# A change to a kernel

A Trainium2 kernel in raw Bass. Each change is traced through the code before it is run; then its result is given, and at the end why.

## The inputs

From the reference program:

~~~python
kernel_name = 'mk_hybrid_d1_jaxref_r4_fc7ed8'
~~~

The reference program's inputs, by name, type and shape:

~~~text
L0_attn_a_query: float32 [2, 1024, 512]
L0_attn_a_Wq: float32 [512, 512]
L0_attn_a_Wk: float32 [512, 512]
L0_attn_a_Wv: float32 [512, 512]
L0_attn_a_Wout: float32 [512, 512]
L0_attn_a_lambda_q1: float32 [16]
L0_attn_a_lambda_k1: float32 [16]
L0_attn_a_lambda_q2: float32 [16]
L0_attn_a_lambda_k2: float32 [16]
L0_attn_a_rms_weight: float32 [32]
L0_attn_b_ln_w: float32 [512]
L0_attn_b_ln_b: float32 [512]
L0_attn_b_W_in: float32 [512, 1536]
L0_attn_b_b_in: float32 [1536]
L0_attn_b_W_out: float32 [512, 512]
L0_attn_b_b_out: float32 [512]
L0_ffn_router_w: float32 [8, 512]
L0_ffn_down_w: float32 [8, 16, 512]
L0_ffn_up_w: float32 [8, 512, 16]
~~~

## The kernel

This version passes the check below. Parts that the changes do not touch are left out, as marked.

~~~python
from contextlib import ExitStack
import numpy as np
import concourse.bass as bass
from concourse import mybir
F32 = mybir.dt.float32
BF16 = mybir.dt.bfloat16
ALU = mybir.AluOpType
ACT = mybir.ActivationFunctionType
AX = mybir.AxisListType
B, T, E = 2, 1024, 512
P = 128
NT = B * T // P
TB = T // P
KC = E // P
H = 16
D = E // H // 2
GH = 4
G = H // GH
NP = 2 * GH
HALF = T // 2
NX, IX = 8, 16
NROPE = E // 2
EPS = 1e-5
# ... lines 24 to 27 left out
ROWS = PIECES + 3
class Step:
    def __init__(self, reg, c, stride, least=0):
        self.reg, self.c, self.stride, self.least = reg, c, stride, least
    def back(self, n):
        return Step(self.reg, self.c - n, self.stride, self.least)
    def exists(self, n):
        return self.reg is not None or 0 <= self.c < n
    def times(self, per, add=0):
        if self.reg is None:
            return self.c * per + add
        return self.reg * (self.stride * per) + (self.c * per + add)
    def reused(self, n):
        return self.reg is not None or self.c >= n
    @property
    def slot(self):
        return self.c % self.stride
    def round(self, per, add=0):
        if self.reg is None:
            return (self.c // self.stride) * per + add
        return self.reg * per + ((self.c // self.stride) * per + add)
    def past(self, n):
        if self.reg is None:
            return self.c - n >= 0
        assert self.stride * self.least + self.c >= n, (self.c, n)
        return True
# ... lines 54 to 62 left out
def wait_alone(eng, sem, value, mark):
    eng.wait_ge(sem, value)
    if not isinstance(value, int):
        eng.sem_inc(mark, 1)
class Chain:
    def __init__(self, eng, sem, step, per, mark=None):
        self.eng, self.sem, self.step, self.per, self.n, self.mark = eng, sem, step, per, 0, mark
    def link(self, ins):
        self.n += 1
        ins.then_inc(self.sem, 1)
        value = self.step.times(self.per, self.n)
        if self.mark:
            wait_alone(self.eng, self.sem, value, self.mark)
        else:
            self.eng.wait_ge(self.sem, value)
    def end(self):
        assert self.n == self.per, (self.n, self.per)
# ... lines 80 to 104 left out
    tri = (np.arange(NX)[None, :] < np.arange(NX)[:, None]).astype(f).reshape(1, NX * NX)
    tri = np.broadcast_to(tri, (P, NX * NX)).copy()
    which = np.zeros((P, NT, B), f)
# ... lines 108 to 114 left out
    x_tiles = a["query"].rearrange("b (n p) e -> (b n) p e", p=P)
# ... lines 116 to 119 left out
    att_scr = nc.dram_tensor("att_scratch", (B * G, P, T), F32, kind="Internal").ap()
# ... lines 121 to 139 left out
def normalise(nc, a, x_tiles, v_scr, ident, xnT):
    R = 4
    with ExitStack() as ctx:
        def sb(name, shape, dt=F32):
            return ctx.enter_context(nc.sbuf_tensor(name, shape, dt))
        def sem(name):
            return ctx.enter_context(nc.semaphore(name))
        mark_sp, mark_pool, mark_dve = (sem(f"n_mark_{e}") for e in ("sp", "pool", "dve"))
# ... lines 148 to 156 left out
        tp = [ctx.enter_context(nc.psum_tensor(f"n_tp{i}", [P, E], F32)) for i in range(R)]
        vp = [ctx.enter_context(nc.psum_tensor(f"n_vp{i}", [P, E], F32)) for i in range(R)]
        s_const, s_mhalf, s_var = sem("n_const"), sem("n_mhalf"), sem("n_var")
        s_x = [sem(f"n_x{i}") for i in range(R)]
        s_stat, s_agg, s_rstd, s_xn = sem("n_stat"), sem("n_agg"), sem("n_rstd"), sem("n_xn")
        s_tp, s_xt, s_big, s_vp, s_v = sem("n_tp"), sem("n_xt"), sem("n_big"), sem("n_vp"), sem("n_v")
# ... lines 163 to 276 left out
NSLOT = 3
NPROB = 4
def attention(nc, a, v_scr, piece_scr, shift_scr, att_scr, ident, xnT):
    NG = B * G
    RU, PU = rows_units(), prob_units()
# ... lines 282 to 285 left out
    with ExitStack() as ctx:
        def sb(name, shape, dt=F32):
            return ctx.enter_context(nc.sbuf_tensor(name, shape, dt))
        def sem(name):
            return ctx.enter_context(nc.semaphore(name))
        mark_sp, mark_pool, mark_dve = (sem(f"a_mark_{e}") for e in ("sp", "pool", "dve"))
# ... lines 292 to 318 left out
        sq = sb("sq", [P, T])
        rs = sb("rs", [P, HALF])
        newton = sb("newton", [P, HALF])
        score = [ctx.enter_context(nc.psum_tensor(f"score{i}", [P, 2, HALF], F32)) for i in range(NSLOT)]
        acc = ctx.enter_context(nc.psum_tensor("acc", [P, HALF], F32))
        misc = ctx.enter_context(nc.psum_tensor("misc", [P, HALF], F32))
        miscb = misc[:].bitcast(BF16)
        s_const, s_lam = sem("a_const"), sem("a_lam")
# ... lines 327 to 361 left out
        def batch(eng, g):
            if g.reg is None:
                return g.c // G
            return eng.snap(g.times(1)) // G
# ... lines 366 to 434 left out
        def _(pe):
# ... lines 436 to 440 left out
            def project(g, name, number):
                h, w = halves(name), int(name[0] == "k")
                pe.wait_ge(s_wg[g.slot], g.round(32, 32))
                take(number)
                base = batch(pe, g) * T + h * HALF
                for c in range(KC):
                    mm = nc.tensor.matmul(misc[:], wg[:, g.slot, c, w], xnT[:, c, bass.ds(base, HALF)],
                                          start=(c == 0), stop=(c == KC - 1))
                mm.then_inc(s_misc, 1)
            def lowpass(g, name, number):
# ... lines 451 to 457 left out
                elif name[0] == "l":
# ... lines 459 to 464 left out
                    for n, (j, col, t0, cnt) in enumerate(win):
                        mm = nc.tensor.matmul(misc[:, t0:t0 + cnt], onat[:, j], near[:, col:col + cnt], start=False,
                                              stop=True, skip_group_check=True)
                else:
                    pe.wait_ge(s_sq, g.times(2, h + 1))
                    mm = nc.tensor.matmul(misc[:], headsum[:], sq[:, h * HALF:(h + 1) * HALF], start=True, stop=True)
                mm.then_inc(s_misc, 1)
            def shifts(g, name, number):
# ... lines 473 to 475 left out
                for i in range(SH):
                    mm = nc.tensor.transpose(miscb[0:3 * NP, i * P:(i + 1) * P],
# ... lines 478 to 485 left out
            def rows(g, n):
# ... lines 487 to 490 left out
                for k in range(cnt):
                    for c0 in range(0, width, HALF):
# ... lines 493 to 495 left out
                        mm = nc.tensor.matmul(score[slot][:, bank, 0:w],
                                              qst[0:PIECES, g.slot, pair + k, i * P:(i + 1) * P],
                                              kst[0:PIECES, g.slot, pair + k, c0:c0 + w], start=True, stop=True)
                        if diag:
                            mm = nc.tensor.matmul(score[slot][:, bank, w - P:w], identb[:], mask_s[:],
                                                  start=False, stop=True, skip_group_check=True)
                mm.then_inc(s_slot, 1)
            def probs(g, m):
                h, j, which, head = PU[m]
# ... lines 505 to 508 left out
                for k in range(2):
                    pair = 2 * (head + k) + which
                    diag = j >= 4 * h
                    mm = nc.tensor.matmul(score[slot][:, k, t0:HALF], kst[0:ROWS, g.slot, pair, j * P:(j + 1) * P],
                                          qst[0:ROWS, g.slot, pair, h * HALF + t0:(h + 1) * HALF],
                                          start=True, stop=True)
                    if diag:
                        mm = nc.tensor.matmul(score[slot][:, k, t0:t0 + P], identb[:], mask_t[:],
                                              start=False, stop=True, skip_group_check=True)
                mm.then_inc(s_slot, 1)
            def values(g, m):
                h, j, which, _ = PU[m]
# ... lines 521 to 526 left out
                for head in range(GH):
                    pslot = (m - 1 + head // 2) % NPROB
                    v = (vg, vn)[which]
                    mm = nc.tensor.matmul(acc[head * 32:head * 32 + 32, t0:HALF],
# ... lines 531 to 567 left out
        def _(dve):
# ... lines 569 to 577 left out
            def project(g, name, number):
                h, w = halves(name), int(name[0] == "k")
                cols = slice(h * HALF, (h + 1) * HALF)
                dve.wait_ge(s_misc, number)
                if g.past(1):
                    dve.wait_ge(s_cosm, g.times(2, w - 1))
                nc.vector.tensor_scalar(raw[:, w, cols], misc[:], (1.0, float(D) ** -0.5)[w], None, ALU.mult)\
                    .then_inc(s_mread, 1)
                if h == 1:
                    wait_alone(dve, s_mread, number, mark_dve)
                    if g.past(1):
                        wait_alone(dve, s_pc, g.times(2, w - 1), mark_dve)
                    nc.vector.stream_shuffle(swapped[:, w], raw[:, w], [i ^ 1 for i in range(32)])\
                        .then_inc(s_swap, 1)
            def lowpass(g, name, number):
# ... lines 593 to 595 left out
                if name[0] == "t":
                    dst, dstb = onat[:, 4 * h:4 * h + 4], onb[:, 4 * h:4 * h + 4]
                    src = misc[:].rearrange("p (j c) -> p j c", j=4)
# ... lines 599 to 635 left out
            def body(g):
                for n in range(NU):
# ... lines 638 to 641 left out
                    src = score[n % NSLOT]
# ... lines 643 to 668 left out
        def _(act):
# ... lines 670 to 684 left out
            def body(g):
                for n in range(NU):
# ... lines 687 to 693 left out
                    src = score[n % NSLOT]
                    for k in range(cnt):
                        s = src[:, k, 0:(i + 1) * P] if cnt == 2 else \
                            src[:].rearrange("p a b -> p (a b)")[:, 0:(i + 1) * P]
                        ins = nc.scalar.activation(s, s, ACT.Exp, bias=nmax[:, pair + k, i:i + 1],
                                                   accum_out=den[:, pair + k, i:i + 1])
# ... lines 700 to 703 left out
                for m in range(NQ):
                    h, j, which, head = PU[m]
# ... lines 706 to 715 left out
        def _(pool):
# ... lines 717 to 741 left out
            def squares(g, h):
# ... lines 743 to 746 left out
                nc.gpsimd.tensor_tensor(sq[:, cols], y[:, cols], y[:, cols], ALU.mult).then_inc(s_sq, 1)
            def normalised(g, h):
# ... lines 749 to 756 left out
                nc.gpsimd.tensor_tensor(y[:, cols], y[:, cols], newton[:], ALU.mult).then_inc(s_att, 1)
# ... lines 758 to 777 left out
R = 4
NH = NX * IX
NHL = NH + NX
class Experts:
    def __init__(self, nc, ctx, pre, w, mark_pool, mark_dve):
        def sb(name, shape, dt=F32):
            return ctx.enter_context(nc.sbuf_tensor(pre + name, shape, dt))
        def sem(name):
            return ctx.enter_context(nc.semaphore(pre + name))
        self.mark_pool, self.mark_dve = mark_pool, mark_dve
        self.nc, self.w = nc, w
        self.x, self.n1, self.x2 = sb("x", [P, R, E]), sb("n1", [P, 2, E]), sb("x2", [P, R, E])
        self.n1T = sb("n1T", [P, 2, E])
        self.st, self.mv, self.rstd = sb("st", [P, R, 6]), sb("mv", [P, R, 2]), sb("rstd", [P, R, 1])
        self.half = sb("half", [P, 1])
# ... lines 793 to 797 left out
        self.s_x, self.s_stat, self.s_var, self.s_rstd = sem("s_x"), sem("s_stat"), sem("s_var"), sem("s_rstd")
        self.s_half, self.s_n1, self.s_t1, self.s_n1T = sem("s_half"), sem("s_n1"), sem("s_t1"), sem("s_n1T")
        self.s_h, self.s_top, self.s_e, self.s_gate = sem("s_h"), sem("s_top"), sem("s_e"), sem("s_gate")
        self.s_ga, self.s_tg, self.s_gaT, self.s_u, self.s_x2 = (sem(n) for n in ("s_ga", "s_tg", "s_gaT", "s_u",
                                                                                 "s_x2"))
    def dve_stats(self, dve, t):
        dve.wait_ge(self.s_x, t.times(1, 1))
        self.nc.vector.bn_stats(self.st[:, t.slot], self.x[:, t.slot]).then_inc(self.s_stat, 1)
        wait_alone(dve, self.s_stat, t.times(2, 1), self.mark_dve)
        self.nc.vector.bn_aggr(self.mv[:, t.slot], self.st[:, t.slot]).then_inc(self.s_stat, 1)
    def dve_norm(self, dve, t):
        dve.wait_ge(self.s_rstd, t.times(1, 1))
        if t.past(2):
            dve.wait_ge(self.s_t1, t.times(1, -1))
        self.nc.vector.tensor_scalar(self.n1[:, t.c % 2], self.x[:, t.slot], self.mv[:, t.slot, 0:1],
                                     self.rstd[:, t.slot], ALU.subtract, ALU.mult).then_inc(self.s_n1, 1)
    def dve_top(self, dve, t, hl):
        dve.wait_ge(self.s_h, t.times(1, 1))
        if t.past(2):
            dve.wait_ge(self.s_e, t.times(2, -2))
        self.nc.vector.tensor_reduce(self.top[:, t.c % 2], hl[:, NH:NHL], AX.X, ALU.max, negate=True)\
            .then_inc(self.s_top, 1)
    def dve_gate(self, dve, t, hl):
        v, k = self.nc.vector, t.c % 2
        ch = Chain(dve, self.s_gate, t, 11)
# ... lines 823 to 828 left out
        ch.link(v.tensor_tensor(self.eq[:], self.eq[:], self.w["tri"][:], ALU.mult))
# ... lines 830 to 840 left out
        v.tensor_tensor(self.ga[:, k].rearrange("p (e i) -> p e i", e=NX),
                        self.e[:, k].rearrange("p (e i) -> p e i", e=NX),
                        self.gate[:].rearrange("p (e o) -> p e o", o=1).broadcast_to([P, NX, IX]), ALU.mult)\
            .then_inc(self.s_ga, 1)
        dve.wait_ge(self.s_ga, t.times(1, 1))
    def dve_sum(self, dve, t, bank):
        dve.wait_ge(self.s_u, t.times(1, 1))
        self.nc.vector.tensor_tensor(self.x2[:, t.slot], bank[:], self.x[:, t.slot], ALU.add).then_inc(self.s_x2, 1)
    def pool_start(self, pool):
        self.nc.gpsimd.memset(self.half[:], -0.5).then_inc(self.s_half, 1)
        pool.wait_ge(self.s_half, 1)
    def pool_rstd(self, pool, t):
# ... lines 853 to 856 left out
        g.tensor_scalar(self.rstd[:, t.slot], self.mv[:, t.slot, 1:2], EPS, None, ALU.add).then_inc(self.s_var, 1)
        wait_alone(pool, self.s_var, t.times(1, 1), self.mark_pool)
        g.tensor_tensor(self.rstd[:, t.slot], self.rstd[:, t.slot], self.half[:], ALU.pow).then_inc(self.s_rstd, 1)
# ... lines 860 to 864 left out
    def act_exps(self, act, t, hl):
        k = t.c % 2
        act.wait_ge(self.s_top, t.times(1, 1))
        if t.past(2):
            act.wait_ge(self.s_ga, t.times(1, -1))
        self.nc.scalar.activation(self.e[:, k], hl[:, 0:NH], ACT.Exp, scale=-1.0).then_inc(self.s_e, 1)
        self.nc.scalar.activation(self.we[:, k], hl[:, NH:NHL], ACT.Exp, bias=self.top[:, k],
                                  accum_out=self.tot[:, k]).then_inc(self.s_e, 1)
    def act_gaT(self, act, t, bank):
        act.wait_ge(self.s_tg, t.times(1, 1))
        if t.past(2):
            act.wait_ge(self.s_u, t.times(1, -1))
        self.nc.scalar.copy(self.gaT[:, t.c % 2], bank[:, 0:P]).then_inc(self.s_gaT, 1)
    def pe_turn(self, pe, t, bank):
        pe.wait_ge(self.s_n1, t.times(1, 1))
        for c in range(KC):
            mm = self.nc.tensor.transpose(bank[:, c * P:(c + 1) * P], self.n1[:, t.c % 2, c * P:(c + 1) * P],
                                          self.w["ident"][:])
        mm.then_inc(self.s_t1, 1)
    def pe_down(self, pe, t, hl):
        pe.wait_ge(self.s_n1T, t.times(1, 1))
        if t.past(1):
            pe.wait_ge(self.s_ga, t.times(1))
        for c in range(KC):
            mm = self.nc.tensor.matmul(hl[:, 0:NHL], self.n1T[:, t.c % 2, c * P:(c + 1) * P], self.w["down"][:, c],
                                       start=(c == 0), stop=(c == KC - 1))
        mm.then_inc(self.s_h, 1)
    def pe_turn_ga(self, pe, t, bank):
        pe.wait_ge(self.s_ga, t.times(1, 1))
        self.nc.tensor.transpose(bank[:, 0:P], self.ga[:, t.c % 2], self.w["ident"][:]).then_inc(self.s_tg, 1)
    def pe_up(self, pe, t, bank):
        pe.wait_ge(self.s_gaT, t.times(1, 1))
        if t.past(1):
            pe.wait_ge(self.s_x2, t.times(1))
        self.nc.tensor.matmul(bank[:], self.gaT[:, t.c % 2], self.w["up"][:], start=True, stop=True)\
            .then_inc(self.s_u, 1)
def middle(nc, a, x_tiles, att_scr, qt_scr, res_scr, w):
    with ExitStack() as ctx:
        def sb(name, shape, dt=F32):
            return ctx.enter_context(nc.sbuf_tensor("m_" + name, shape, dt))
        def sem(name):
            return ctx.enter_context(nc.semaphore("m_" + name))
        mark_sp, mark_pool, mark_dve = (sem(f"m_mark_{e}") for e in ("sp", "pool", "dve"))
        def bank(name):
            return ctx.enter_context(nc.psum_tensor("m_" + name, [P, E], F32))
        ident, wab, bout = w["ident"], w["wab"], w["bout"]
        ex = Experts(nc, ctx, "m_", w, mark_pool, mark_dve)
        wo = sb("wo", [P, KC, E])
        rms = sb("rms", [P, 1])
        win = sb("win", [P, KC, 3 * E])
        lnw, lnb, ones = sb("lnw", [P, KC]), sb("lnb", [P, KC]), sb("ones", [P, P])
        lnbb = sb("lnbb", [P, KC, P])
        bin_ = sb("bin", [P, 3 * E])
        wout = sb("wout", [P, KC, E])
        which = sb("which", [P, NT, B])
        aT = sb("aT", [P, 2, KC, P])
        xin = sb("xin", [P, 2, E])
        rope = sb("rope", [P, 2, 2, NROPE])
        st2, mv2 = sb("st2", [P, R, 6]), sb("mv2", [P, R, 2])
        r1, v2, r12 = sb("r1", [P, R, 1]), sb("v2", [P, R, 1]), sb("r12", [P, R, 1])
        n2, h2 = sb("n2", [P, 2, E]), sb("h2", [P, 2, E])
        hT = sb("hT", [P, 2, E])
        q, k, v = sb("q", [P, 2, E]), sb("k", [P, 2, E]), sb("v", [P, 2, E])
        sw, sq = sb("sw", [P, NROPE]), sb("sq", [P, E])
        ss, rinv = sb("ss", [P, 2, 1]), sb("rinv", [P, 2, 1])
        wr = sb("wr", [P, 2, B])
        qT = sb("qT", [P, 2, KC, P])
# ... lines 932 to 938 stand in the diff
        s_ss, s_rope, s_kv, s_qr, s_wr, s_acc, s_tq, s_qT = (sem(n) for n in ("ss", "rope", "kv", "qr", "wr", "acc",
                                                                             "tq", "qT"))
        s_res, s_tail, s_fold2, s_ropein, s_wrc, s_rrc = (sem(n) for n in ("res", "tail", "fold2", "ropein", "wrc",
                                                                          "rrc"))
# ... lines 943 to 949 stand in the diff
        def batch(eng, t):
            return t.c // TB if t.reg is None else eng.snap(t.times(1)) // TB
        def by2(t, per, add=0):
            if t.reg is None:
                return (t.c // 2) * per + add
# ... lines 955 to 1000 stand in the diff
                    pe.wait_ge(s_in[t.c % 2], by2(t, 32, 32))
                    if t.past(1):
                        pe.wait_ge(ex.s_x, t.times(1))
                    for c in range(KC):
                        mm = mmul(bw[:], aT[:, t.c % 2, c], wo[:, c], start=(c == 0), stop=(c == KC - 1))
                    mm.then_inc(s_w, 1)
                t = s.back(1)
                if t.exists(NT):
                    if t.past(4):
                        pe.wait_ge(s_qT, t.times(1, -3))
                    ex.pe_turn(pe, t, t0)
                t = s.back(3)
                if t.exists(NT):
                    pe.wait_ge(s_h2, t.times(1, 1))
                    if t.past(1):
                        pe.wait_ge(ex.s_gaT, t.times(1, 1))
# ... lines 1017 to 1034 stand in the diff
                    pe.wait_ge(s_wr, t.times(1, 1))
# ... lines 1036 to 1060 stand in the diff
                mm = nc.tensor.transpose(t1[:, c * B:(c + 1) * B], arow[:, c * P:(c + 1) * P], ident[0:B, 0:B])
            mm.then_inc(s_tail, 1)
        @block.vector
# ... lines 1064 to 1084 stand in the diff
                    dve.wait_ge(s_w, t.times(1, 1))
                    if t.past(R):
# ... lines 1087 to 1092 stand in the diff
                    dve.wait_ge(s_k, t.times(1, 1))
                    if t.past(2):
                        dve.wait_ge(s_acc, t.times(1, -1))
# ... lines 1096 to 1128 stand in the diff
                    if t.past(2):
                        dve.wait_ge(s_res, t.times(2, -2))
                        dve.wait_ge(s_t2, t.times(1, -1))
                    vec.tensor_scalar(n2[:, t.c % 2], ex.x2[:, t.slot], mv2[:, t.slot, 0:1], r1[:, t.slot],
# ... lines 1133 to 1138 stand in the diff
            dve.wait_ge(s_tail, 2)
            vec.tensor_copy(acol[:], t1[:, 0:KC * B].rearrange("p (c b) -> p c b", b=B)).then_inc(s_tail, 1)
            dve.wait_ge(s_tail, 3)
            for b in range(B):
                for c in range(KC):
                    vec.tensor_scalar(wab[:, b, c], wout[:, c], acol[:, c, b:b + 1], None, ALU.mult)\
                        .then_inc(s_tail, 1)
        @block.scalar
        def _(act):
            nc.scalar.preload_act_table_set("exp_and_others")
            def body(s):
                t = s.back(1)
                if t.exists(NT):
                    ex.act_n1T(act, t, t0)
                t = s.back(3)
                if t.exists(NT):
                    act.wait_ge(s_t2, t.times(1, 1))
# ... lines 1156 to 1161 stand in the diff
                    if t.reused(2):
                        act.wait_ge(s_qTd[t.c % 2], by2(t, 16))
                    nc.scalar.copy(qT[:, t.c % 2].rearrange("p c t -> p (c t)"), t0[:]).then_inc(s_qT, 1)
# ... lines 1165 to 1184 stand in the diff
        @block.gpsimd
        def _(pool):
            g = nc.gpsimd
            ex.pool_start(pool)
            def rotate(t, x, base):
                i = t.c % 2
                ch = Chain(pool, s_rope, t, 8, mark_pool)
# ... lines 1192 to 1195 left out
                sn = rope[:, i, 1].rearrange("p (n two) -> p n two", two=2)
                ch.link(g.tensor_tensor(swp[:, :, 0], pairs[:, :, 1], sn[:, :, 0], ALU.mult))
                ch.link(g.tensor_tensor(swp[:, :, 1], pairs[:, :, 0], sn[:, :, 1], ALU.mult))
                ch.link(g.tensor_tensor(left, left, rope[:, i, 0], ALU.mult))
                ch.link(g.tensor_tensor(left, left, sw[:], ALU.add))
            def body(s):
# ... lines 1202 to 1207 stand in the diff
                    pool.dma_start(rope[:, i], a["c_rope"].rearrange("(n p) (two e) -> n p two e", p=P, two=2)
                                   [bass.ds(modulo(pool, t), 1)].rearrange("n p two e -> p (n two) e"))\
                        .then_inc(s_ropein, 16)
                    wait_alone(pool, s_ropein, t.times(16, 16), mark_pool)
                    wait_alone(pool, s_ss, t.times(1, 1), mark_pool)
                    rotate(t, k, 0)
                    wait_alone(pool, s_qb, t.times(1, 1), mark_pool)
                    rotate(t, q, 4)
                    pool.sem_inc(s_qr, 1)
                    ch = Chain(pool, s_wrc, t, 1, mark_pool)
                    if t.past(2):
                        wait_alone(pool, s_acc, t.times(1, -1), mark_pool)
                    ch.link(g.tensor_tensor(rinv[:, i], ss[:, i], ex.half[:], ALU.pow))
                    g.tensor_tensor(wr[:, i], which[:, bass.ds(t.times(1), 1)].rearrange("p t b -> p (t b)"),
                                    rinv[:, i].broadcast_to([P, B]), ALU.mult).then_inc(s_wr, 1)
# ... lines 1223 to 1241 stand in the diff
                    g.tensor_tensor(res[:, t.slot], ex.x2[:, t.slot], n2[:, t.c % 2], ALU.add).then_inc(s_res, 1)
                    wait_alone(pool, s_res, t.times(2, 1), mark_pool)
                    g.tensor_tensor(res[:, t.slot], res[:, t.slot], bout[:], ALU.add).then_inc(s_res, 1)
# ... lines 1245 to 1251 stand in the diff
def last(nc, a, out_tiles, qt_scr, res_scr, w):
    with ExitStack() as ctx:
        def sb(name, shape, dt=F32):
            return ctx.enter_context(nc.sbuf_tensor("l_" + name, shape, dt))
        def sem(name):
            return ctx.enter_context(nc.semaphore("l_" + name))
        mark_sp, mark_pool, mark_dve = (sem(f"l_mark_{e}") for e in ("sp", "pool", "dve"))
        def bank(name):
            return ctx.enter_context(nc.psum_tensor("l_" + name, [P, E], F32))
        ex = Experts(nc, ctx, "l_", w, mark_pool, mark_dve)
        qT, res = sb("qT", [P, R, KC, P]), sb("res", [P, R, E])
        z = [bank("z0"), bank("z1")]
        t0, t1, hl, bu = bank("t0"), bank("t1"), bank("hl"), bank("bu")
        s_in = [sem(f"in{i}") for i in range(R)]
# ... lines 1266 to 1269 left out
        def _(sp):
            def body(t):
                if t.past(R):
                    sp.wait_ge(ex.s_x, t.times(1, 1 - R))
                sp.dma_start(qT[:, t.slot], qt_scr[bass.ds(t.times(1), 1)].rearrange("a p c t -> p (a c) t"))\
                    .then_inc(s_in[t.slot], 16)
                sp.dma_start(res[:, t.slot], res_scr[bass.ds(t.times(1), 1)].rearrange("a p e -> p (a e)"))\
                    .then_inc(s_in[t.slot], 16)
            steps(sp, NT, R, 2 * R, NT, body)
        @block.tensor
        def _(pe):
            def body(s):
                t = s
                if t.exists(NT):
                    pe.wait_ge(s_in[t.slot], t.round(32, 32))
                    if t.past(2):
                        pe.wait_ge(ex.s_x, t.times(1, -1))
                    b = t.c // TB if t.reg is None else pe.snap(t.times(1)) // TB
                    for c in range(KC):
                        rhs = w["wab"][:, bass.ds(b, 1), c].rearrange("p b e -> p (b e)")
                        mm = nc.tensor.matmul(z[t.c % 2][:], qT[:, t.slot, c], rhs, start=(c == 0), stop=(c == KC - 1))
                    mm.then_inc(s_z, 1)
# ... lines 1292 to 1297 left out
                if t.exists(NT):
                    if t.past(1):
                        pe.wait_ge(ex.s_gaT, t.times(1))
                    ex.pe_turn_ga(pe, t, t1)
                t = s.back(1)
                if t.exists(NT):
                    ex.pe_down(pe, t, hl)
                t = s.back(2)
                if t.exists(NT):
                    ex.pe_up(pe, t, bu)
            steps(pe, NT, R, 2 * R, NT + 2, body)
        @block.vector
        def _(dve):
            def body(s):
                t = s
                if t.exists(NT):
                    dve.wait_ge(s_z, t.times(1, 1))
                    if t.past(R):
                        dve.wait_ge(ex.s_x2, t.times(1, 1 - R))
                    nc.vector.tensor_tensor(ex.x[:, t.slot], z[t.c % 2][:], res[:, t.slot], ALU.add)\
                        .then_inc(ex.s_x, 1)
                    ex.dve_stats(dve, t)
                t = s.back(1)
                if t.exists(NT):
                    ex.dve_top(dve, t, hl)
                t = s.back(2)
                if t.exists(NT):
                    if t.reused(R):
                        dve.wait_ge(s_out[t.slot], t.round(16))
                    ex.dve_sum(dve, t, bu)
                t = s
                if t.exists(NT):
                    ex.dve_norm(dve, t)
                t = s.back(1)
                if t.exists(NT):
                    ex.dve_gate(dve, t, hl)
# ... lines 1334 to 1348 left out
        def _(pool):
            ex.pool_start(pool)
            def body(s):
# ... lines 1352 to 1355 left out
                if t.exists(NT):
                    wait_alone(pool, ex.s_x2, t.times(1, 1), mark_pool)
                    pool.dma_start(out_tiles[bass.ds(t.times(1), 1)].rearrange("a p e -> p (a e)"),
                                   ex.x2[:, t.slot]).then_inc(s_out[t.slot], 16)
# ... lines 1360 to 1388 left out
~~~

## The check

Each version is built for the chip and then run in the instruction-level simulator with its race detector on. The run must end, and the outputs must be finite and agree with the reference within bounds. A version can fail by a data race, a semaphore race, a deadlock, NaN or inf, wrong values, a read of memory that it has not written, or a refusal by the build. The simulator fills memory that was never written with NaN and refuses most reads of bytes that still belong to an earlier tile.

## Change 1, to the kernel above

~~~diff
--- before.py
+++ after.py
@@ -932,7 +932,7 @@
         arow = sb("arow", [B, E])
         acol = sb("acol", [P, KC, B])
         t0, t1, hl, bw, bu, b0, b1, ba = (bank(n) for n in ("t0", "t1", "hl", "bw", "bu", "b0", "b1", "ba"))
-        s_const, s_prep, s_bias, s_fold = sem("const"), sem("prep"), sem("bias"), sem("fold")
+        s_const, s_constb, s_prep, s_bias, s_fold = (sem(n) for n in ("const", "constb", "prep", "bias", "fold"))
         s_in = [sem(f"in{i}") for i in range(2)]
         s_w, s_st2, s_rr, s_n2, s_h2 = sem("w"), sem("st2"), sem("rr"), sem("n2"), sem("h2")
         s_t2, s_hT, s_q, s_k, s_v, s_kb, s_vb, s_qb = (sem(n) for n in ("t2", "hT", "q", "k", "v", "kb", "vb", "qb"))
@@ -943,7 +943,7 @@
         res = sb("res", [P, R, E])
         s_resd = [sem(f"resd{i}") for i in range(R)]
         s_qTd = [sem(f"qTd{i}") for i in range(2)]
-        NCONST = 13 + GH
+        NCONST, NCONSTB = 6 + GH, 6 + KC
         block = ctx.enter_context(nc.Block())
         def modulo(eng, t):
             return t.c % TB if t.reg is None else eng.snap(t.times(1)) % TB
@@ -955,46 +955,52 @@
             return t.reg * (t.stride // 2 * per) + ((t.c // 2) * per + add)
         @block.sync
         def _(sp):
+            def load_tile(t):
+                if t.past(2):
+                    wait_alone(sp, ex.s_x, t.times(1, -1), mark_sp)
+                time = modulo(sp, t)
+                b4 = batch(sp, t) * G
+                k_ = t.c % 2
+                sp.dma_start(aT[:, k_], att_scr[bass.ds(b4, G), :, bass.ds(time * P, P)]
+                             .rearrange("g p t -> p g t")).then_inc(s_in[k_], 16)
+                sp.dma_start(xin[:, k_], x_tiles[bass.ds(t.times(1), 1)].rearrange("a p e -> p (a e)"))\
+                    .then_inc(s_in[k_], 16)
             consts = [(wo[:], a["Wout"].rearrange("(c p) n -> p c n", p=P)),
-                      (win[:], a["W_in"].rearrange("(c p) n -> p c n", p=P)),
-                      (lnw[:], a["ln_w"].rearrange("(c p) -> p c", p=P)),
-                      (lnb[:], a["ln_b"].rearrange("(c p) -> p c", p=P)),
-                      (bin_[:], a["b_in"].rearrange("(o n) -> o n", o=1).broadcast_to([P, 3 * E])),
-                      (bout[:], a["b_out"].rearrange("(o n) -> o n", o=1).broadcast_to([P, E])),
-                      (wout[:], a["W_out"].rearrange("(c p) n -> p c n", p=P)),
-                      (which[:], a["c_which"].rearrange("p (t b) -> p t b", b=B)),
                       (ident[:], a["c_ident"]),
-                      (w["tri"][:], a["c_tri"].rearrange("p (e f) -> p e f", e=NX)),
                       (w["down"][:, :, 0:NH], a["down_w"].rearrange("(c p) e i -> p c (e i)", p=P)),
                       (w["down"][:, :, NH:NHL], a["router_w"].rearrange("(c p) e -> p c e", p=P)),
+                      (w["tri"][:], a["c_tri"].rearrange("p (e f) -> p e f", e=NX)),
                       (w["up"][:], a["up_w"].rearrange("e i h -> (e i) h"))]
             consts += [(rms[n * 2 * D:(n + 1) * 2 * D], a["rms_weight"].rearrange("(p o) -> p o", o=1))
                        for n in range(GH)]
-            assert len(consts) == NCONST
+            later = [(bout[:], a["b_out"].rearrange("(o n) -> o n", o=1).broadcast_to([P, E])),
+                     (which[:], a["c_which"].rearrange("p (t b) -> p t b", b=B)),
+                     (lnw[:], a["ln_w"].rearrange("(c p) -> p c", p=P)),
+                     (lnb[:], a["ln_b"].rearrange("(c p) -> p c", p=P)),
+                     (bin_[:], a["b_in"].rearrange("(o n) -> o n", o=1).broadcast_to([P, 3 * E]))]
+            later += [(win[:, c], a["W_in"].rearrange("(c p) n -> c p n", p=P)[c]) for c in range(KC)]
+            later += [(wout[:], a["W_out"].rearrange("(c p) n -> p c n", p=P))]
+            assert (len(consts), len(later)) == (NCONST, NCONSTB)
             for dst, src in consts:
                 sp.dma_start(dst, src, allow_slow_non_contiguous=True).then_inc(s_const, 16)
+            load_tile(Step(None, 0, R))
+            load_tile(Step(None, 1, R))
+            for dst, src in later:
+                sp.dma_start(dst, src, allow_slow_non_contiguous=True).then_inc(s_constb, 16)
             def body(t):
-                if t.exists(NT):
-                    if t.past(2):
-                        wait_alone(sp, ex.s_x, t.times(1, -1), mark_sp)
-                    time = modulo(sp, t)
-                    b4 = batch(sp, t) * G
-                    k_ = t.c % 2
-                    sp.dma_start(aT[:, k_], att_scr[bass.ds(b4, G), :, bass.ds(time * P, P)]
-                                 .rearrange("g p t -> p g t")).then_inc(s_in[k_], 16)
-                    sp.dma_start(xin[:, k_], x_tiles[bass.ds(t.times(1), 1)].rearrange("a p e -> p (a e)"))\
-                        .then_inc(s_in[k_], 16)
+                if t.reg is not None or t.c >= 2:
+                    load_tile(t)
             steps(sp, NT, R, 2 * R, NT, body)
         @block.tensor
         def _(pe):
             mmul = nc.tensor.matmul
             pe.wait_ge(s_const, 16 * NCONST)
-            pe.wait_ge(s_prep, 1)
-            for n, b in enumerate((b0, b1, bw)):
+            pe.wait_ge(s_fold, KC)
+            def project(t, b, part, done):
                 for c in range(KC):
-                    mm = mmul(b[:], lnbb[:, c], win[:, c, n * E:(n + 1) * E], start=(c == 0), stop=(c == KC - 1))
-                mm.then_inc(s_bias, 1)
-            pe.wait_ge(s_fold, 4)
+                    mm = mmul(b[:], hT[:, t.c % 2, c * P:(c + 1) * P], win[:, c, part * E:(part + 1) * E],
+                              start=(c == 0), stop=(c == KC - 1))
+                mm.then_inc(done, 1)
             def body(s):
                 t = s
                 if t.exists(NT):
@@ -1017,18 +1023,43 @@
                     for c in range(KC):
                         mm = nc.tensor.transpose(t1[:, c * P:(c + 1) * P], h2[:, t.c % 2, c * P:(c + 1) * P], ident[:])
                     mm.then_inc(s_t2, 1)
+                t = s.back(2)
+                if t.exists(NT):
+                    if s.back(3).exists(NT):
+                        pe.wait_ge(s_hT, s.back(3).times(1, 1))
+                    ex.pe_turn_ga(pe, t, t1)
+                t = s.back(1)
+                if t.exists(NT):
+                    ex.pe_down(pe, t, hl)
+                t = s.back(2)
+                if t.exists(NT):
+                    ex.pe_up(pe, t, bu)
+                if s.reg is None and s.c == 2:
+                    pe.wait_ge(s_constb, 16 * NCONSTB)
+                    pe.wait_ge(s_prep, 1)
+                    for n, b in enumerate((b0, b1, ba)):
+                        for c in range(KC):
+                            mm = mmul(b[:], lnbb[:, c], win[:, c, n * E:(n + 1) * E], start=(c == 0),
+                                      stop=(c == KC - 1))
+                        mm.then_inc(s_bias, 1)
+                if s.reg is None and s.c == 3:
+                    pe.wait_ge(s_fold2, 3 + KC)
+                t = s.back(3)
+                if t.exists(NT):
+                    pe.wait_ge(s_hT, t.times(1, 1))
+                    for n, (b, done) in enumerate(((b0, s_k), (b1, s_v))):
+                        if t.past(1):
+                            pe.wait_ge((s_qb, s_vb)[n], t.times(1))
+                        project(t, b, 1 + n, done)
                 t = s.back(4)
                 if t.exists(NT):
                     pe.wait_ge(s_qr, t.times(1, 1))
                     pe.wait_ge(ex.s_n1T, s.back(1).times(1, 1) if s.back(1).exists(NT) else NT)
+                    if t.past(1) and not s.back(1).exists(NT):
+                        pe.wait_ge(s_qT, t.times(1))
                     for c in range(KC):
                         mm = nc.tensor.transpose(t0[:, c * P:(c + 1) * P], q[:, t.c % 2, c * P:(c + 1) * P], ident[:])
                     mm.then_inc(s_tq, 1)
-                t = s.back(2)
-                if t.exists(NT):
-                    if s.back(3).exists(NT):
-                        pe.wait_ge(s_hT, s.back(3).times(1, 1))
-                    ex.pe_turn_ga(pe, t, t1)
                 t = s.back(4)
                 if t.exists(NT):
                     pe.wait_ge(s_kv, t.times(1, 1))
@@ -1036,25 +1067,10 @@
                     one = t.reg is None
                     mmul(ba[0:B, :], wr[:, t.c % 2], k[:, t.c % 2], start=(one and t.c == 0),
                          stop=(one and t.c == NT - 1)).then_inc(s_acc, 1)
-                t = s.back(1)
-                if t.exists(NT):
-                    ex.pe_down(pe, t, hl)
                 t = s.back(3)
                 if t.exists(NT):
-                    pe.wait_ge(s_hT, t.times(1, 1))
-                    for n, (b, done) in enumerate(((b0, s_k), (b1, s_v), (b0, s_q))):
-                        col = (1, 2, 0)[n] * E
-                        if n == 2:
-                            pe.wait_ge(s_kb, t.times(1, 1))
-                        elif t.past(1):
-                            pe.wait_ge((s_qb, s_vb)[n], t.times(1))
-                        for c in range(KC):
-                            mm = mmul(b[:], hT[:, t.c % 2, c * P:(c + 1) * P], win[:, c, col:col + E],
-                                      start=(c == 0), stop=(c == KC - 1))
-                        mm.then_inc(done, 1)
-                t = s.back(2)
-                if t.exists(NT):
-                    ex.pe_up(pe, t, bu)
+                    pe.wait_ge(s_kb, t.times(1, 1))
+                    project(t, b0, 0, s_q)
             steps(pe, NT, R, 2 * R, NT + 4, body)
             pe.wait_ge(s_tail, 1)
             for c in range(KC):
@@ -1064,21 +1080,9 @@
         def _(dve):
             vec = nc.vector
             dve.wait_ge(s_const, 16 * NCONST)
-            vec.tensor_copy(lnbb[:], lnb[:].rearrange("p (c o) -> p c o", o=1).broadcast_to([P, KC, P]))\
-                .then_inc(s_prep, 1)
             for c in range(KC):
                 vec.tensor_scalar(wo[:, c], wo[:, c], rms[:], 1.0 - LAMBDA_INIT, ALU.mult, ALU.mult)\
-                    .then_inc(s_fold2, 1)
-            dve.wait_ge(s_fold2, KC)
-            dve.sem_inc(s_fold, 1)
-            for n, b in enumerate((b0, b1, bw)):
-                dve.wait_ge(s_bias, n + 1)
-                vec.tensor_tensor(bin_[:, n * E:(n + 1) * E], bin_[:, n * E:(n + 1) * E], b[:], ALU.add)\
-                    .then_inc(s_fold2, 1)
-            for c in range(KC):
-                vec.tensor_scalar(win[:, c], win[:, c], lnw[:, c:c + 1], None, ALU.mult).then_inc(s_fold2, 1)
-            dve.wait_ge(s_fold2, 3 + 2 * KC)
-            dve.sem_inc(s_fold, 3)
+                    .then_inc(s_fold, 1)
             def body(s):
                 t = s
                 if t.exists(NT):
@@ -1087,6 +1091,19 @@
                         dve.wait_ge(ex.s_x2, t.times(1, 1 - R))
                     vec.tensor_tensor(ex.x[:, t.slot], bw[:], xin[:, t.c % 2], ALU.add).then_inc(ex.s_x, 1)
                     ex.dve_stats(dve, t)
+                t = s.back(1)
+                if t.exists(NT):
+                    ex.dve_top(dve, t, hl)
+                t = s.back(2)
+                if t.exists(NT):
+                    ex.dve_sum(dve, t, bu)
+                    dve.wait_ge(ex.s_x2, t.times(1, 1))
+                    vec.bn_stats(st2[:, t.slot], ex.x2[:, t.slot]).then_inc(s_st2, 1)
+                    wait_alone(dve, s_st2, t.times(2, 1), mark_dve)
+                    vec.bn_aggr(mv2[:, t.slot], st2[:, t.slot]).then_inc(s_st2, 1)
+                t = s
+                if t.exists(NT):
+                    ex.dve_norm(dve, t)
                 t = s.back(3)
                 if t.exists(NT):
                     i = t.c % 2
@@ -1096,33 +1113,9 @@
                     vec.tensor_tensor(k[:, i], b0[:], bin_[:, E:2 * E], ALU.add).then_inc(s_kb, 1)
                     dve.wait_ge(s_v, t.times(1, 1))
                     vec.tensor_tensor(v[:, i], b1[:], bin_[:, 2 * E:3 * E], ALU.add).then_inc(s_vb, 1)
-                    dve.wait_ge(s_q, t.times(1, 1))
-                    if t.past(2):
-                        dve.wait_ge(s_tq, t.times(1, -1))
-                    vec.tensor_tensor(q[:, i], b0[:], bin_[:, 0:E], ALU.add).then_inc(s_qb, 1)
-                t = s
-                if t.exists(NT):
-                    ex.dve_norm(dve, t)
                 t = s.back(1)
                 if t.exists(NT):
-                    ex.dve_top(dve, t, hl)
-                t = s.back(2)
-                if t.exists(NT):
-                    ex.dve_sum(dve, t, bu)
-                    dve.wait_ge(ex.s_x2, t.times(1, 1))
-                    vec.bn_stats(st2[:, t.slot], ex.x2[:, t.slot]).then_inc(s_st2, 1)
-                    wait_alone(dve, s_st2, t.times(2, 1), mark_dve)
-                    vec.bn_aggr(mv2[:, t.slot], st2[:, t.slot]).then_inc(s_st2, 1)
-                t = s.back(1)
-                if t.exists(NT):
                     ex.dve_gate(dve, t, hl)
-                t = s.back(3)
-                if t.exists(NT):
-                    i = t.c % 2
-                    dve.wait_ge(s_rope, t.times(8, 4))
-                    dve.wait_ge(s_ss, t.times(1, 1))
-                    dve.wait_ge(s_vb, t.times(1, 1))
-                    vec.tensor_tensor(k[:, i], k[:, i], v[:, i], ALU.mult).then_inc(s_kv, 1)
                 t = s.back(2)
                 if t.exists(NT):
                     dve.wait_ge(s_rr, t.times(5, 5))
@@ -1133,6 +1126,32 @@
                                       ALU.subtract, ALU.mult).then_inc(s_n2, 1)
                     vec.tensor_scalar(h2[:, t.c % 2], ex.x2[:, t.slot], mv2[:, t.slot, 0:1], r12[:, t.slot],
                                       ALU.subtract, ALU.mult).then_inc(s_h2, 1)
+                t = s.back(3)
+                if t.exists(NT):
+                    i = t.c % 2
+                    dve.wait_ge(s_q, t.times(1, 1))
+                    if t.past(2):
+                        dve.wait_ge(s_tq, t.times(1, -1))
+                    vec.tensor_tensor(q[:, i], b0[:], bin_[:, 0:E], ALU.add).then_inc(s_qb, 1)
+                t = s.back(3)
+                if t.exists(NT):
+                    i = t.c % 2
+                    dve.wait_ge(s_rope, t.times(8, 4))
+                    dve.wait_ge(s_ss, t.times(1, 1))
+                    dve.wait_ge(s_vb, t.times(1, 1))
+                    vec.tensor_tensor(k[:, i], k[:, i], v[:, i], ALU.mult).then_inc(s_kv, 1)
+                if s.reg is None and s.c == 1:
+                    dve.wait_ge(s_constb, 16 * NCONSTB)
+                    vec.tensor_copy(lnbb[:], lnb[:].rearrange("p (c o) -> p c o", o=1).broadcast_to([P, KC, P]))\
+                        .then_inc(s_prep, 1)
+                if s.reg is None and s.c == 2:
+                    for n, b in enumerate((b0, b1, ba)):
+                        dve.wait_ge(s_bias, n + 1)
+                        vec.tensor_tensor(bin_[:, n * E:(n + 1) * E], bin_[:, n * E:(n + 1) * E], b[:], ALU.add)\
+                            .then_inc(s_fold2, 1)
+                    for c in range(KC):
+                        vec.tensor_scalar(win[:, c], win[:, c], lnw[:, c:c + 1], None, ALU.mult).then_inc(s_fold2, 1)
+                    dve.wait_ge(s_fold2, 3 + KC)
             steps(dve, NT, R, 2 * R, NT + 4, body)
             dve.wait_ge(s_acc, NT)
             vec.tensor_copy(arow[:], ba[0:B, :]).then_inc(s_tail, 1)
@@ -1156,6 +1175,20 @@
                     if t.past(2):
                         act.wait_ge(s_q, t.times(1, -1))
                     nc.scalar.copy(hT[:, t.c % 2], t1[:]).then_inc(s_hT, 1)
+                t = s.back(2)
+                if t.exists(NT):
+                    ex.act_gaT(act, t, t1)
+                t = s.back(1)
+                if t.exists(NT):
+                    ex.act_exps(act, t, hl)
+                t = s.back(3)
+                if t.exists(NT):
+                    act.wait_ge(s_kb, t.times(1, 1))
+                    if t.past(1):
+                        act.wait_ge(s_ss, t.times(1))
+                    if t.past(2):
+                        act.wait_ge(s_wr, t.times(1, -1))
+                    nc.scalar.activation(sq[:], k[:, t.c % 2], ACT.Square, accum_out=ss[:, t.c % 2]).then_inc(s_ss, 1)
                 t = s.back(4)
                 if t.exists(NT):
                     act.wait_ge(s_tq, t.times(1, 1))
@@ -1165,20 +1198,6 @@
                     act.wait_ge(s_qT, t.times(1, 1))
                     act.dma_start(qt_scr[bass.ds(t.times(1), 1)].rearrange("a p c t -> p (a c) t"), qT[:, t.c % 2])\
                         .then_inc(s_qTd[t.c % 2], 16)
-                t = s.back(2)
-                if t.exists(NT):
-                    ex.act_gaT(act, t, t1)
-                t = s.back(1)
-                if t.exists(NT):
-                    ex.act_exps(act, t, hl)
-                t = s.back(3)
-                if t.exists(NT):
-                    act.wait_ge(s_kb, t.times(1, 1))
-                    if t.past(1):
-                        act.wait_ge(s_ss, t.times(1))
-                    if t.past(2):
-                        act.wait_ge(s_wr, t.times(1, -1))
-                    nc.scalar.activation(sq[:], k[:, t.c % 2], ACT.Square, accum_out=ss[:, t.c % 2]).then_inc(s_ss, 1)
             steps(act, NT, R, 2 * R, NT + 4, body)
             for i in range(2):
                 act.wait_ge(s_qTd[i], 16 * (NT // 2))
@@ -1202,6 +1221,21 @@
                 t = s
                 if t.exists(NT):
                     ex.pool_rstd(pool, t)
+                t = s.back(2)
+                if t.exists(NT):
+                    ch = Chain(pool, s_rr, t, 5, mark_pool)
+                    wait_alone(pool, s_st2, t.times(2, 2), mark_pool)
+                    if t.past(3):
+                        wait_alone(pool, s_h2, t.times(1, -2), mark_pool)
+                    var = mv2[:, t.slot, 1:2]
+                    x1, x2, x3 = r1[:, t.slot], v2[:, t.slot], r12[:, t.slot]
+                    ch.link(g.tensor_scalar(x1, var, EPS, None, ALU.add))
+                    ch.link(g.tensor_tensor(x1, x1, ex.half[:], ALU.pow))
+                    ch.link(g.tensor_scalar(x2, var, x1, x1, ALU.mult, ALU.mult))
+                    ch.link(g.tensor_scalar(x2, x2, EPS, None, ALU.add))
+                    g.tensor_tensor(x2, x2, ex.half[:], ALU.pow).then_inc(s_rrc, 1)
+                    wait_alone(pool, s_rrc, t.times(1, 1), mark_pool)
+                    ch.link(g.tensor_tensor(x3, x1, x2, ALU.mult))
                 t = s.back(3)
                 if t.exists(NT):
                     i = t.c % 2
@@ -1223,19 +1257,6 @@
                     wait_alone(pool, s_wr, t.times(1, 1), mark_pool)
                 t = s.back(2)
                 if t.exists(NT):
-                    ch = Chain(pool, s_rr, t, 5, mark_pool)
-                    wait_alone(pool, s_st2, t.times(2, 2), mark_pool)
-                    if t.past(3):
-                        wait_alone(pool, s_h2, t.times(1, -2), mark_pool)
-                    var = mv2[:, t.slot, 1:2]
-                    x1, x2, x3 = r1[:, t.slot], v2[:, t.slot], r12[:, t.slot]
-                    ch.link(g.tensor_scalar(x1, var, EPS, None, ALU.add))
-                    ch.link(g.tensor_tensor(x1, x1, ex.half[:], ALU.pow))
-                    ch.link(g.tensor_scalar(x2, var, x1, x1, ALU.mult, ALU.mult))
-                    ch.link(g.tensor_scalar(x2, x2, EPS, None, ALU.add))
-                    g.tensor_tensor(x2, x2, ex.half[:], ALU.pow).then_inc(s_rrc, 1)
-                    wait_alone(pool, s_rrc, t.times(1, 1), mark_pool)
-                    ch.link(g.tensor_tensor(x3, x1, x2, ALU.mult))
                     wait_alone(pool, s_n2, t.times(1, 1), mark_pool)
                     if t.reused(R):
                         wait_alone(pool, s_resd[t.slot], t.round(16), mark_pool)
@@ -1245,7 +1266,7 @@
                     wait_alone(pool, s_res, t.times(2, 2), mark_pool)
                     pool.dma_start(res_scr[bass.ds(t.times(1), 1)].rearrange("a p e -> p (a e)"), res[:, t.slot])\
                         .then_inc(s_resd[t.slot], 16)
-            pool.wait_ge(s_const, 16 * NCONST)
+            pool.wait_ge(s_constb, 16 * NCONSTB)
             steps(pool, NT, R, 2 * R, NT + 4, body)
             for i in range(R):
                 pool.wait_ge(s_resd[i], 16 * (NT // R))
~~~

### Trace

1. Hunks in order.
- Semaphore `s_constb` is added. `NCONST` becomes `6 + GH`, and `NCONSTB` is `6 + KC`.
- SP: the constants are split into two lists, tiles 0 and 1 are loaded between them, and `win` arrives in KC pieces.
- PE: the bias matmuls move to the end of step 2's expert work and use `b0, b1, ba`. The body is reordered, and `s_fold2` is waited on at step 3.
- DVE: `s_fold` now counts the `wo` scaling. `lnbb` is written in step 1, the bias and `win` fold run in step 2, and the body is reordered.
- ACT: the `qT` copy moves last.
- Pool: the `rr` chain moves ahead of rope, and the start wait becomes `s_constb`.

2. Counts. `consts` holds wo, ident, down, router, tri and up, which is 6, plus GH rms pieces. `later` holds bout, which, lnw, lnb and bin_, which is 5, plus KC win pieces plus wout, giving 6 + KC. The assert holds. Each DMA adds 16, and every waiter asks for the full total, so partial completions cannot satisfy a wait.

3. Who reads the late constants, and after what?
- Pool reads `which` and `bout` after `pool.wait_ge(s_constb, 16 * NCONSTB)`. Nothing it reads is in the early list, and `ex.half` is its own.
- DVE reads lnb, lnw, bin_, win and wout after its step 1 wait.
- PE waits for `s_constb` and `s_prep` before reading win and lnbb.
- PE and DVE read ident, tri, down, up, wo and rms after `s_const`.
- For tiles 0 and 1, `past(2)` is false, so SP issues `later` without blocking. Pool's initial wait therefore cannot hang.

4. Tile loading. Preloads 0 and 1 go to `aT[:,0]` and `aT[:,1]`, each adding 32 to its own `s_in`. The body skips c = 0 and 1, and tile 2 waits for `s_x` >= 1. PE asks `by2(t, 32, 32)`: tile 0 needs 32, and tile 2 needs 64. Tile 2's DMAs are issued only after tile 0's x is written, hence after its 32 was consumed. No increment can be mistaken for another.

5. The `wo` fold. Four tensor_scalars each increment `s_fold`, and PE waits for KC = 4. The counts agree, and no `s_fold` increments remain elsewhere in the changed lines.

6. Bias at steps 1 to 3. DVE step 1 needs PE wo(1), turn(0), down(0), ACT and Pool rstd(1), then issues `lnbb`. PE step 2 reaches `s_prep` after up(0). DVE step 2 needs s_h for tile 1, s_u for tile 0 and rr(0), all available before the bias; then it waits for `s_bias` 1, 2, 3. Can win be scaled while PE still reads it? The third wait covers all twelve matmuls. PE at step 3 waits for `s_fold2` >= 3 + KC = 7 before projecting into b0 and reading win. Its earlier step 3 work needs x(2), n1(2), h2(0) and ga(1), all issued by DVE before the fold. No cycle forms there. DVE itself waits for 7 before reading `bin_` at step 3.

7. `ba` holds the third bias. DVE's read is counted in the 7. Accumulation of tile 0 comes at step 4 with `start=(one and t.c == 0)`, so it clears the bits and overwrites the bias. For tiles 1 to 15 start is false and they add, as intended.

8. Bank t0. turn(s-1) waits for `s_qT` >= s-4, which covers q tile s-5 from the previous step: at s = 5 that is 1. q transpose (s-4) waits for `s_n1T` >= s, so ACT has read tile s-1. At s = 17 no turn intervenes between q tiles 12 and 13, and the new `pe.wait_ge(s_qT, t.times(1))` asks 13, meaning tile 12 is copied. At 18 and 19 it asks 14 and 15. At s = 16, turn(15) has already waited for 12, covering tile 11.

9. Bank t1. h2(s-3) waits for gaT(s-3). For tile 0 that wait is skipped, but up(0) at step 2 waited for `s_gaT` >= 1. turn_ga(s-2) waits for hT(s-3). At s = 18, h2(15) asks gaT 16, and no later ga exists. Each handover has its wait.

10. hl, bu, b0 and b1. down(s-1) waits for ga(s-2), whose gate follows the exps. up(s-2) waits for x2(s-3). k(s-3) waits for qb(s-4), v waits for vb(s-4), and q waits for kb(s-3), so b0 alternates safely. At tile 0 the k/v waits are absent, but `s_fold2` stands in.

11. SBUF reuse.
- hT tile s-3 reuses slot s-5. ACT asks `s_q` >= s-4, and q is still the last projection on PE, which completes matmuls in program order.
- k waits for acc(s-5), which follows kv(s-5), so v is free too.
- q waits for tq(s-5).
- x2 tile s-2 overwrites s-6, whose Pool reader is res(s-6). DVE's n2(s-3), in the preceding step, waited for `s_res` >= 2(s-4), reaching tile s-5.
- n2(s-2) waits for `s_res` up to tile s-4, and h2 waits for t2(s-4).
- `ss` is guarded by `s_wr`.

12. Is there a cycle in a steady step, s = 10?
- PE: wo10, turn9, h2T7, ga8, down9, up8, kv-project7, qT6, acc6, q-project7.
- DVE: x10, top9, sum8, norm10, k/v7, gate9, n2/h2 8, q7, kv7.
- ACT: n1T9, hT7, gaT8, exps9, square7, qT6.
- Pool: rstd10, rr8, rope7, res8.

DVE top9 needs down9, which needs n1T9 and ga8 (DVE step 9). sum8 needs up8, hence gaT8, hence ga-transpose 8, hence hT7, hence h2T7, which used h2(7) from step 9. norm10 needs rstd10, at the head of Pool's step. gate9 needs exps9, before square7. n2/h2 8 needs rr8, now ahead of rope7. Rope needs square7 and then q7; q7 needs q-project7 behind qT6 and acc6, which need Pool and DVE results of step 9. Then kv7 needs half of rope7. Every arrow points to earlier rows or an earlier step.

13. Had `rr` stayed after rope, n2 before q on DVE would have closed a cycle; the Pool hunk moves it. Only the res part stays behind, and it needs n2(8), issued before q7.

14. Ends. At steps 16 to 19 the `exists` tests drop tiles above 15. Step 19 does qT15 and acc15, giving `s_acc` = 16, and the tail then uses t1 after hT(15). In the loop, the new `back(4).past(1)` is safe if the first looped step is 8; `steps` itself is left out.

15. Operands. `win[:, c]` is [P, 3E], and its source piece has the same shape. Pool's moved instructions touch only SBUF. Each bias output is 512 fp32, one bank. Space is unchanged but for one semaphore.

16. Weighing. No fault was found. The riskiest new access is the late `win` and `bin_` fold beside running tiles; `pe.wait_ge(s_fold2, 3 + KC)` and DVE's own wait close it. Next is t0 in the drain steps, closed by the added `s_qT` wait. The left-out lines (the `steps` body and the waits in `act_n1T`) carry the remaining doubt. The forecast is a pass.

Verdict before the run: it passes the check (chance of passing: 87 in 100).

### Result

The version passed the check.

## Why change 1 passed

A near version failed with a data race:

~~~text
PsumBankConflict: PSUM bank conflict (core 0): PE WRITE(m_t0) and the earlier Activation READ(m_t0) both use PSUM bank 0, partitions 0-31, and nothing orders them: the earlier instruction is Activation instruction #1102 and engine PE is only synchronized with Activation instructions through #1101.
Prior Instruction I-11572 : ACT TensorCopy wait:S[m_qTd0]>=112 out=[dt.float32@m_qT_set:[[1024, 128], [1, 512]]] in=[dt.float32@m_t0_set:[[512, 128], [1, 512]]]  update:S[m_qT]++1
[cut]
~~~

From that version to this one:

~~~diff
--- before.py
+++ after.py
@@ -1056,4 +1056,6 @@
                     pe.wait_ge(s_qr, t.times(1, 1))
                     pe.wait_ge(ex.s_n1T, s.back(1).times(1, 1) if s.back(1).exists(NT) else NT)
+                    if t.past(1) and not s.back(1).exists(NT):
+                        pe.wait_ge(s_qT, t.times(1))
                     for c in range(KC):
                         mm = nc.tensor.transpose(t0[:, c * P:(c + 1) * P], q[:, t.c % 2, c * P:(c + 1) * P], ident[:])
~~~

The easiest place to break was bank `t0` in the drain. The change puts ACT's `qT` copy after the `Square`. Before it, ACT copied tile t-1, then squared tile t. Pool's `wait_alone(pool, s_ss, ...)` and PE's `pe.wait_ge(s_qr, t.times(1, 1))` therefore carried that copy's completion to PE. In the new order `s_qr` proves the square but not that copy.

Through step 16, `pe_turn`'s preceding `s_qT` wait covers the copy. At steps 17 and 18, the projection's `s_hT` wait (15, then 16) does, because ACT makes that `hT` after the previous step's copy. At step 19 neither wait runs. Tile 15's q transpose would overwrite `t0` while ACT may still be reading tile 14. The added `pe.wait_ge(s_qT, t.times(1))` asks 15, which is tile 14's copy.

The near message fits. `m_qTd0>=112` is `by2(t, 16)` with t = 14. PE is synchronized only through Activation #1101, likely tile 15's square, while the read is #1102. The PE write is likely tile 15's transpose.

The deciding rule comes from the message and the PSUM page: two engines on one bank and quadrant need an ordering. The simulator pass proves nothing about the chip; on hardware, not run.

The trace in hindsight. The forecast was right. Step 8 decided it: it recounted the `t0` handovers, 1 at step 5, 12 at step 16, then 13, 14 and 15, and named the added `s_qT` wait. Step 8 did not separate steps 17 and 18, already covered by `s_hT`, from step 19, where the new wait alone closes the race, nor did it name the old cover through `s_ss` and `s_qr`. Step 13's cycle argument holds by the code; that variant is not run. Step 14 rested on the left-out body of `steps`, and step 16 left doubt over `act_n1T`; the pass settles both for the simulated build.

To carry over. When a PSUM reader moves later in its engine's order, find which later instruction's semaphore had vouched for it, and recheck each drain step where another stage's wait has dropped out.
